# A change to a kernel

A Trainium2 kernel in raw Bass. Each change is traced through the code before it is run; then its result is given, and at the end why.

## The inputs

From the reference program:

~~~python
kernel_name = 'mk_gnn_preln_d2_gnn_r16_b816f7'
~~~

The reference program's inputs, by name, type and shape:

~~~text
x: float32 [6250, 128]
src: int32 [206250]
dst: int32 [206250]
L0_gnn_W_enc: float32 [128, 128]
L0_gnn_b_enc: float32 [128]
L0_gnn_msg_W1: float32 [2, 128, 256]
L0_gnn_msg_b1: float32 [2, 128]
L0_gnn_msg_W2: float32 [2, 128, 128]
L0_gnn_msg_b2: float32 [2, 128]
L0_gnn_upd_W: float32 [2, 128, 256]
L0_gnn_upd_b: float32 [2, 128]
L0_gnn_ln_g: float32 [2, 128]
L0_gnn_ln_b: float32 [2, 128]
L0_gnn_W_out: float32 [128, 128]
L0_gnn_b_out: float32 [128]
L1_gnn_Wl: float32 [3, 128, 128]
L1_gnn_bl: float32 [3, 128]
L1_gnn_Wr: float32 [3, 128, 128]
~~~

## The kernel

This version passes the check below. Parts that the changes do not touch are left out, as marked.

~~~python
from contextlib import ExitStack
import concourse.bass as bass
from concourse import mybir
F32 = mybir.dt.float32
BF16 = mybir.dt.bfloat16
F16 = mybir.dt.float16
I32 = mybir.dt.int32
U8 = mybir.dt.uint8
F32R = mybir.dt.float32r
ALU = mybir.AluOpType
ACT = mybir.ActivationFunctionType
AX = mybir.AxisListType.X
N = 6250
E = 206250
D = 128
# ... lines 16 to 24 left out
CP = 2
CROW = CP * D
# ... lines 27 to 30 left out
CELL = 128
GROUP = 4
PAIRED = NT // 2
# ... lines 34 to 41 left out
BEGIN = [sum(MARKED[:n]) for n in range(BATCH + 1)]
# ... lines 43 to 47 left out
RG = 4
# ... lines 49 to 55 left out
GW = 32
KS = (NT + 3) // 4
HALVES = [list(range(0, 6)), list(range(6, KS))]
SPARE = KS - 1
SPARE_J = 3
BAND = GW // 2
FULL = NT // 4
VISIT = [len(ks) for ks in HALVES]
SLOT = [0, 1, 2, 0, 1, 2, 3]
SPAN = [3, 4]
# ... lines 66 to 92 left out
        self.eng, self.sem, self.base, self.k, self.i, self.per = eng, sem, 0, 0, None, 0
# ... lines 94 to 104 left out
        self.base, self.k, self.i, self.per = self.base + self.k, 0, i, per
# ... lines 106 to 108 left out
def build(nc, x, src, dst, W_enc, b_enc, msg_W1, msg_b1, msg_W2, msg_b2, upd_W, upd_b, ln_g, ln_b,
          W_out, b_out, Wl, bl, Wr, out):
    with ExitStack() as ctx:
# ... lines 112 to 115 left out
        table_dram = [nc.dram_tensor(f"table_{n}", [N, CROW], F16, kind="Internal").ap() for n in "ab"]
        sums_dram = [nc.dram_tensor(f"sums_{u}", [N + P, W], F32, kind="Internal").ap() for u in range(2)]
        rows_dram = nc.dram_tensor("rows_of_h", [N, LP * D], F16, kind="Internal").ap()
        nodes_dram = nc.dram_tensor("nodes_of_h", [N, D], F32, kind="Internal").ap()
        far_dram = nc.dram_tensor("rows_far", [N, CROW], F16, kind="Internal").ap()
        cells_dram = nc.dram_tensor("cells_kept", [PAIRED, 128, 2 * NT * 126], F16, kind="Internal").ap()
        slots_dram = [nc.dram_tensor(f"slots_turned_{n}", [NT + 2, KS, RG * CELL], dt, kind="Internal").ap() for n, dt in (("from", F16), ("to", U8))]
        regroup_dram = nc.dram_tensor("slots_regrouped", [128, 2, RG, NT * KS], BF16, kind="Internal").ap()
        stack_dram = nc.dram_tensor("rows_stacked", [RG * GW, NT, CROW], F16, kind="Internal").ap()
# ... lines 125 to 134 left out
        TABQ = tabf[:, 0:NT * 2 * D].bitcast(F16).rearrange("p (n t e) -> p n t e", n=2, t=NT)
        TABH = tabf[0:P, 0:NT * 2 * D].bitcast(F16).rearrange("p (n t c d) -> p n t c d", n=2, t=NT, c=CP)
        TABL = tabf[0:P, 0:NT * LP * D // 2].bitcast(F16).rearrange("p (t c d) -> p t c d", t=NT, c=LP)
# ... lines 138 to 152 left out
        before = sb("before", [P, P])
# ... lines 154 to 171 left out
        ones_bf = sb("ones_bf", [128, 128], BF16)
        ident_bf = sb("ident_bf", [128, 128], BF16)
        ident_h = sb("ident_h", [128, 128], F16)
        growth = sb("growth", [128, 3])
        unscale = sb("unscale", [128, L0])
        below_bf = sb("below_bf", [128, 128], BF16)
        col1 = sb("col1", [128, 128], BF16)
        row1 = sb("row1", [128, 1])
        band = sb("band", [128, BOTH], BF16)
        in_band = sb("in_band", [128, 1])
        tilec = sb("tilec", [128, 2, NT + 2])
        junk = sb("junk", [P, 1])
        zrow = sb("zrow", [P, W])
        to_slots = sb("to_slots", [128, RG, NT + 1, KS], BF16)
        row32 = sb("row32", [CP * GW, 1])
        colg = sb("colg", [128, 126], BF16)
        ovidx = sb("ovidx", [128, PAIRED + 1], I32)
        ovto = sb("ovto", [128, NT])
        ovcur = sb("ovcur", [128, 2], I32)
        ovrow = sb("ovrow", [128, LP * D], F16)
        ovone = sb("ovone", [128, 2, 126], F16)
        lo = sb("lo", [1, RG * (NT + 2)])
        loi = sb("loi", [1, RG * (NT + 2)], I32)
        placed = sb("placed", [128, 2])
        missing = sb("missing", [1, 2])
        missingi = sb("missingi", [1, 1], I32)
        arena_words = 11808
        STAGE_USED = 2 * 2 * 128 + 3 * 2 * D + 3 * 2 * 2 * D + 3 * 2 * D
        STAGE_WORDS = PB * 2 * D * 4 + 4 * 128
        arena = sb("arena", [128, arena_words])
        kept_words = KEPT * 126 // 2
        KEPT_AT = 4 * 128
        assert KEPT_AT + KEPT_BUFFERS * kept_words <= arena_words and CHUNKS % KEPT_BUFFERS == 0
        def carver(memory, words):
            at = [0]
            def carve(shape, dt=F32):
                n = 1
                for k in shape[1:]:
                    n *= k
                size = (n + 1) // 2 if dt in (BF16, F16) else n
                a = memory[0:shape[0], at[0]:at[0] + size]
                at[0] += size
                assert at[0] <= words, (at[0], words)
                if dt != F32:
                    a = a.bitcast(dt)[:, 0:n]
                dims = " ".join(f"d{k}" for k in range(1, len(shape)))
                return a.rearrange(f"p ({dims}) -> p {dims}", **{f"d{k}": shape[k] for k in range(1, len(shape))})
            return carve
        carve = carver(tabf[:, 0:(NW + L0) * D], (NW + L0) * D)
        squares = carve([128, 2 * L0, D])
        bias2 = carve([1, 2 * L0, D])
        bound = carve([128, L0, D])
        raised = carve([128, L0, D])
        lifted = carve([128, L0, D])
        power = carve([128, L0, D])
        inverse = raised
        scalei = lifted.bitcast(I32)
        carve = carver(arena, STAGE_WORDS)
        hT = carve([128, 2, 2, 128])
        carve = carver(arena, STAGE_WORDS)
        aT = carve([128, 2, 2, 128])
        spread = carve([P, 3, 2, D])
        raws = carve([P, 3, 2, 2, D])
        selfm = carve([P, 3, 2, D])
        carve = carver(arena, arena_words)
        srci = carve([P, ET], I32)
        dsti = carve([P, ET], I32)
        sidx = carve([P, 2], I32)
        didx = carve([P, 2], I32)
        widx = carve([P, 2], I32)
        dcol = carve([P, 2])
        drep = carve([P, 2, P])
        same = carve([P, 2, P])
        earlier = carve([P, 2, P])
        nearl = carve([P, 2])
        wsel = carve([P, 2, 2])
        rows = carve([P, 2, 2, CP, D], F16)
        part = carve([P, 2, 2, D])
        msum = carve([P, 2, W])
        msg = carve([P, 2, W])
        carve = carver(arena, arena_words)
        toN = [carve([P, n * RG * CELL], F16) for n in SPAN]
        toE = [carve([128, n, RG, GW]) for n in SPAN]
# ... lines 255 to 261 stand in the diff
            slist[0][n] = [carve([128, 4 * RG * CELL], F16), carve([CP * GW, RG * CELL]).bitcast(U8)]
        msgs = carve([128, CELL_RING, RG, W + 1])
        cur = carve([STACKED, 2, RG, D], F16)
        carve = carver(tabf[:, NT * 2 * D:2 * half], 2 * half - NT * 2 * D)
        stack_in = [carve([CP * GW, RG, D], F16) for _ in range(2)]
        for n in range(2):
            slist[1][n] = [carve([128, 4 * RG * CELL], F16), carve([CP * GW, RG * CELL]).bitcast(U8)]
        carve = carver(arena, arena_words)
        oneE = carve([128, MARKS, max(MARKED) * GROUP, 2, 126], BF16)
        cells = carve([128, RING, GROUP, 126], F16)
        curS2 = carve([128, 2 * NT, 2, 2], BF16)
        kept = [arena[:, KEPT_AT + n * kept_words:KEPT_AT + (n + 1) * kept_words].bitcast(F16) for n in range(KEPT_BUFFERS)]
        carve = carver(Hf, NT * D)
        one_cell = carve([128, 2, COLS, NT], BF16)
        payload = carve([128, BOTH, PAY], BF16)
        one_slot1 = carve([128, COLS, CELL], BF16)
        carve = carver(AGGf, NT * W)
        one_slot0 = carve([128, COLS, CELL], BF16)
        ranks_bf = carve([128, 2, RG, RK * NT], BF16)
        prod = carve([128, COLS, NT], BF16)
        extra4 = carve([128, NT, RG, 2])
        one_slot = [one_slot0, one_slot1]
        carve = carver(tabf[:, (NW + L0) * D:half], half - (NW + L0) * D)
        from_slots = carve([128, RG, NT, KS], BF16)
        ovint = carve([128, RG, PAIRED], I32)
        squares_lin = carve([128, 2 * L1, D])
        bias2_lin = carve([1, 2, D])
        carve = carver(Hf, NT * D)
        dstl = carve([P, ET], I32)
        samp = carve([P, NT])
        carve = carver(AGGf, NT * W)
        less = carve([P, NT, RG * (NT + 2)], BF16)
        carve = carver(arena, arena_words)
        win = carve([128, 2, BOTH], I32)
        node = carve([128, 2, BOTH])
        s_of = carve([128, 2, BOTH])
        scale = carve([128, 2, BOTH])
        local = carve([128, BOTH])
        loops = carve([128, BOTH])
        inside = carve([128, 2, BOTH])
        group0 = carve([128, BOTH])
        group1 = carve([128, BOTH])
        off2 = carve([128, 2, BOTH, 2], BF16)
        to2 = carve([128, 2, BOTH, 2], BF16)
        q1 = carve([128, BOTH, 2], BF16)
        rank = carve([128, BOTH])
        selfe = carve([128, 2, BOTH])
        others = carve([128, 2, BOTH])
        selfto = carve([128, 2, BOTH])
        quot = carve([128, 2, 3, BOTH])
        first = carve([128, 2, 3, BOTH])
        keep = carve([128, BOTH])
        code = carve([128, BOTH])
        code2 = carve([128, BOTH, 2], BF16)
        one_k = carve([128, BOTH, KW], BF16)
        placing = carve([128, BOTH])
        slot0 = carve([128, BOTH])
        over = carve([128, BOTH], BF16)
        otot = carve([128, 2 * RG], BF16)
        oslot = carve([128, BOTH])
        slot1 = carve([128, BOTH, 2], BF16)
        rtot = carve([128, 2, RG, NT], BF16)
        Sb = carve([128, 2, 2, TURN_TO // RG, RG], BF16)
        filled = carve([128, RG, NT * KS])
        ovf = carve([128, RG, NT])
        b2rep = carve([D, L0 + 1, P])
        counti = carve([128, 128], I32)
        rowi = carve([128, 1], I32)
        tilei = carve([128, 2, NT + 2], I32)
        junki = carve([P, 1], I32)
        STb = carve([TURNED, 2, 2, CELL], F16)
        STu = carve([128, 2, CELL // 2], F32).bitcast(U8).rearrange("p v (u e) -> p v u e", u=2)[:, :, :, 0:CELL]
        starts_at = carve([128, RG, NT + 2])
        xn = carve([P, 2, D])
        psum = ctx.enter_context(nc.psum_tensor("psum", [128, 8, 512], F32))
        bank = [psum[:, k, :] for k in range(8)]
        psRank = psum[:, 0:RG, 0:RK * NT]
        psTot, psSlot, psTurn, psCount = bank[4], bank[5], bank[6], bank[7]
        psMsg, psA = [bank[1]] + bank[4:8], bank[2:4]
        psCell, psOver = bank[4:8], bank[7][:, 256:256 + BOTH]
# ... lines 342 to 397 left out
        g_rows = [[sem(f"general_rows_gathered{k}_{u}") for u in range(2)] for k in range(L0 + L1 - 1)]
# ... lines 399 to 405 left out
        g_add = [[sem(f"general_sums_added{k}_{u}") for u in range(2)] for k in range((L0 + L1 + 1) // 2)]
# ... lines 407 to 438 left out
        f_list = [[sem(f"cells_slot_list_loaded{w}_{n}") for n in range(2)] for w in range(2)]
# ... lines 440 to 443 left out
        f_gat = sem("cells_rows_gathered")
# ... lines 445 to 447 left out
        f_ovi = sem("cells_overflow_index_copied")
        f_over = sem("cells_overflow_rows_gathered")
        f_far = sem("cells_overflow_rows_ready_for_tiles")
# ... lines 451 to 477 left out
        def hold(eng, name, s, value):
            eng.wait_ge(s, value)
            eng.sem_inc(gate[name], 1)
# ... lines 481 to 530 left out
        def sort_sp(sp, load_weights):
# ... lines 532 to 542 left out
            with sp.Fori(2, SORTS - 1) as i:
# ... lines 544 to 546 left out
            for n, held in enumerate((from_slots, to_slots)):
                for j in range(RG):
                    sp.dma_start(regroup_dram[:, n, j].rearrange("(g r) e -> r g e", g=RG),
                                 held[j * GW:(j + 1) * GW, :, 0:NT].rearrange("r g t k -> r g (t k)")).then_inc(o_move, 16)
            for g in range(RG):
                sp.dma_start(ovidx[g * GW:(g + 1) * GW, 0:PAIRED], ovint[SPARE_J * GW:(SPARE_J + 1) * GW, g, :]).then_inc(o_move, 16)
        def sort_pool(pool, prepare_weights, scale_weights):
            step = Steps(pool, o_pool)
            def starts(m, v):
# ... lines 556 to 559 left out
                step.did(pool.tensor_scalar(f[0], s_of[:, v], float(GW), 1.0, ALU.mult, ALU.add))
# ... lines 561 to 565 left out
                a = step.did(pool.tensor_scalar(f[1], q[2], float(4 * GW), None, ALU.mult))
# ... lines 567 to 571 left out
            with pool.Fori(0, SORTS // 2 - 1) as i:
# ... lines 573 to 577 left out
        def sort_pe(pe, prepare_weights):
# ... lines 579 to 626 left out
            def turn(m, starting=False):
# ... lines 628 to 630 left out
                for u in range(2):
                    t = pe.transpose(psTurn[0:128, u * CELL // 2:(u + 1) * CELL // 2].bitcast(BF16), Sb[:, u].rearrange("p a k g -> p (a k g)"),
# ... lines 633 to 653 left out
            with pe.Fori(0, SORTS // 2 - 1) as i:
# ... lines 655 to 683 left out
        def sort_act(act, prepare_weights):
# ... lines 685 to 695 left out
            def store(m, v, at, tiles, stored):
# ... lines 697 to 699 left out
                turned = psTurn[:, 0:CELL].bitcast(BF16).rearrange("p (u e) -> p u e", u=2)
# ... lines 701 to 739 left out
            with act.Fori(0, SORTS // 2 - 1) as i:
# ... lines 741 to 764 left out
        def sort_dve(dve, input_step):
# ... lines 766 to 779 left out
            def find_cells(m, v, tiles):
# ... lines 781 to 783 left out
                dve.sem_inc(o_read, 1)
# ... lines 785 to 799 left out
                dve.sem_inc(o_s, 1)
# ... lines 801 to 818 left out
            def pick_ranks(n, u):
# ... lines 820 to 823 left out
                dve.sem_inc(o_prod, 1)
# ... lines 825 to 828 left out
            def place(m, v, starting=False):
                a = step.did(dve.scalar_tensor_tensor(out=keep, in0=rank, scalar=float(GW), in1=others[:, v], op0=ALU.is_lt, op1=ALU.mult))
# ... lines 831 to 853 left out
            def pick_and_find(m, n, v, w, tiles, starting):
# ... lines 855 to 868 left out
                dve.sem_inc(o_prod, 1)
                p = fold()
                step.after(a)
                dve.sem_inc(o_read, 1)
# ... lines 873 to 886 left out
                dve.sem_inc(o_prod, 1)
# ... lines 888 to 895 left out
                dve.sem_inc(o_s, 1)
                step.after(p)
                p = step.did(dve.scalar_tensor_tensor(out=keep, in0=rank, scalar=float(GW), in1=others[:, v], op0=ALU.is_lt, op1=ALU.mult))
# ... lines 899 to 932 left out
            def find_slots(m, starting=False):
                dve.wait_ge(o_ovr, m + 1)
                a = step.did(dve.scalar_tensor_tensor(out=oslot, in0=psOver, scalar=float(SPARE_J * GW + 1), in1=over, op0=ALU.add, op1=ALU.mult))
# ... lines 936 to 938 left out
                for u in range(2):
                    if not starting:
                        dve.wait_ge(o_perm, m * 2 + (u - 1))
                    dve.tensor_tensor(pairs(one_slot[u]), columns(col1, CELL, COLS), along(slot1[:, u * COLS:(u + 1) * COLS], CELL), ALU.is_equal
# ... lines 943 to 968 left out
            with dve.Fori(0, SORTS // 2 - 1) as i:
# ... lines 970 to 975 left out
            spare = slice(SPARE_J * GW, (SPARE_J + 1) * GW)
            step.did(dve.tensor_scalar(filled, to_slots[:, :, 0:NT].rearrange("p g t k -> p g (t k)"), 0.0, None, ALU.is_gt))
            step.did(dve.tensor_scalar(in_band[:], row1[:], float(SPARE_J * GW + BAND), None, ALU.is_le))
# ... lines 979 to 990 left out
            dve.sem_inc(o_flag, 1)
# ... lines 992 to 996 left out
        def group_done(i, k, pos, extra=0):
            return i * BODY + (BODY + k * (PAIRED * BODY + extra) + pos + 1)
# ... lines 999 to 1012 left out
        def visit_base(kk):
            return LEAD + sum(NT * VISIT[q % 2] for q in range(kk))
        def ahead(kk, lead):
            return {0: 0, 1: kk // 2, 2: 2 * kk, 3: 3 * (kk // 2)}[lead]
        def visit_done(i, kk, pos, lead=0):
            return i * VISIT[kk % 2] + (visit_base(kk) + ahead(kk, lead) + pos + 1)
        def before_visit(i, kk, pos, lead=0):
            n = VISIT[kk % 2]
            at = pos % n
            return visit_done(i, kk, pos - (n - 3 if at < 3 else 3 if at < 6 else n), lead)
        def part_of(at):
            return 0 if at < 3 else 1
        def part_end(kk, half):
            return 2 if half == 0 else VISIT[kk % 2] - 1
# ... lines 1027 to 1036 left out
        def cells_sp(sp, l):
            def lists(kk, w, half, at, free):
# ... lines 1039 to 1041 left out
                for a, rows in ((0, 128), (1, CP * GW)):
                    sp.dma_start(slist[w][half][a][0:rows, 0:(k1 - k0) * RG * CELL], slots_dram[a][at, k0:k1, :]
                                 .rearrange("o k e -> o (k e)").to_broadcast([rows, (k1 - k0) * RG * CELL])).then_inc(f_list[w][half], 16)
            def stack(w, at, free):
                sp.wait_ge(f_cur[1], free)
                for c in range(CP):
                    sp.dma_start(stack_in[w][c * GW:(c + 1) * GW], stack_dram[:, at, c * D:(c + 1) * D].rearrange("(g i) o d -> (o i) g d", g=RG)).then_inc(f_stk[w], 16)
# ... lines 1049 to 1055 left out
            for c in range(NB_LOOPS):
# ... lines 1057 to 1059 left out
                for a, b in ((0, WIDE), (WIDE, P)):
                    sp.dma_start(far_dram.rearrange("(p t) d -> p t d", p=P)[a:b, c * TB:(c + 1) * TB, :].rearrange("p t d -> p (t d)"),
# ... lines 1062 to 1067 left out
            for h in range(2):
                kk = 2 * l + h
                def ask(i, w):
                    for half in range(2):
                        lists(kk, 1 - w, half, bass.ds(i * 2 + (w + 2), 1), i * 4 + part_done(kk, w - 1, half))
                        if half == 0:
                            stack(1 - w, bass.ds(i * 2 + (w + 1), 1), i * 2 + (1 + tiles_before(kk, True) + w))
                def pair(i):
                    for w in range(2):
                        ask(i, w)
                if h:
                    with sp.Fori(0, NT // 2 - 1) as i:
                        pair(i)
                else:
                    for half in range(2):
                        lists(kk, 0, half, slice(3, 4), part_done(kk, 0, half))
                        if half == 0:
                            stack(0, slice(2, 3), 2 + tiles_before(kk, True))
                    with sp.Fori(1, TB * (NB_LOOPS - 1) // 2 - 1) as i:
                        pair(i)
                    sp.wait_ge(f_stack[2], 16 * (l + 1))
                    with sp.Fori(TB * (NB_LOOPS - 1) // 2 - 1, NT // 2 - 1) as i:
                        pair(i)
                for half in range(2):
                    lists(kk, 1, half, slice(NT, NT + 1), part_done(kk, NT - 3, half))
                    if half == 0:
                        stack(1, slice(NT - 1, NT), 1 + tiles_before(kk, True) + NT - 2)
                if h == 0:
                    for half in range(2):
                        lists(kk + 1, 0, half, slice(1, 2), part_done(kk, NT - 2, half))
                        if half == 0:
                            stack(0, slice(0, 1), 1 + tiles_before(kk, True) + NT - 1)
                else:
                    lists(kk, 0, 0, slice(NT, NT + 1), part_done(kk, NT - 2, 0))
                    stack(0, slice(NT - 1, NT), 1 + tiles_before(kk, True) + NT - 1)
        def linear_factors(pool):
            step = Steps(pool, s_factor)
            squared = reach[:, 0, :]
            def power_of_two(to, at, raised, lifted):
                a = step.did(pool.tensor_scalar(raised, at, 2.0 ** 23, None, ALU.mult))
                hold(pool, "pool", s_factor, a)
                a = step.did(pool.tensor_tensor(lifted, at, raised, ALU.add))
                hold(pool, "pool", s_factor, a)
                a = step.did(pool.tensor_tensor(to, lifted, raised, ALU.subtract))
                hold(pool, "pool", s_factor, a)
            hold(pool, "pool", s_norms, 5)
            step.did(pool.tensor_scalar(growing[:, L1 + 1:L1 + 3], norms[:, 2 * L1:2 * L1 + 2], 4.0 * 3.0, None, ALU.mult))
            step.did(pool.memset(growing[:, 0:1], 4.0 * D))
            a = step.did(pool.tensor_tensor(reach[:, 1, 0:2], norms[:, 0:2], norms[:, L1:L1 + 2], ALU.add))
            hold(pool, "pool", s_factor, a)
            a = step.did(pool.tensor_scalar(reach[:, 2, 0:2], reach[:, 1, 0:2], 3.0, None, ALU.mult))
            hold(pool, "pool", s_factor, a)
            for l in range(1, L1):
                a = step.did(pool.tensor_scalar(growing[:, l:l + 1], reach[:, 2, l - 1:l], growing[:, l - 1:l], growing[:, L1 + l:L1 + l + 1],
                                                ALU.mult, ALU.add))
                hold(pool, "pool", s_factor, a)
            a = step.did(pool.tensor_tensor(reach[:, 3, :], growing[:, 0:L1], widest[:], ALU.mult))
            hold(pool, "pool", s_factor, a)
            a = step.did(pool.tensor_scalar(squared, reach[:, 3, :], EPS, None, ALU.add))
            hold(pool, "pool", s_factor, a)
            power_of_two(reach[:, 3, :], squared, reach[:, 1, :], reach[:, 2, :])
            a = step.did(pool.tensor_scalar(reach[:, 4, :], reach[:, 3, :].bitcast(I32), -0.5, float((2 * (127 + TOP) + 127) << 22),
                                            ALU.mult, ALU.add))
            hold(pool, "pool", s_factor, a)
            a = step.did(pool.tensor_copy(reachi[:, 0, :], reach[:, 4, :]))
            hold(pool, "pool", s_factor, a)
            power_of_two(reach[:, 5, :], reachi[:, 0, :].bitcast(F32), reach[:, 1, :], reach[:, 2, :])
            a = step.did(pool.tensor_scalar(reach[:, 6, :], reach[:, 5, :].bitcast(I32), -1.0, float(254 << 23), ALU.mult, ALU.add))
            hold(pool, "pool", s_factor, a)
            pool.tensor_copy(reachi[:, 1, :], reach[:, 6, :]).then_inc(s_mean, 1)
            for l in range(L1):
                pool.tensor_scalar(wT[:, LIN_L + l, :], wT[:, LIN_L + l, :], reach[:, 5, l:l + 1], None, ALU.mult).then_inc(s_lin, 1)
        def scaled_means(pool):
            hold(pool, "pool", s_mean, 2)
            for l in range(L1):
                pool.tensor_scalar(invdegs[l][:, 1:NT + 1], invdeg[:], reachi[0:P, 1, l:l + 1].bitcast(F32), None, ALU.mult).then_inc(s_mean, 1)
        def cells_pool(pool, l):
            hold(pool, "pool", m_low, (l + 1) * DUOS)
            hold(pool, "pool", m_self, (l + 1) * DUOS)
            pool.memset(msgs[:, :, :, D:W], 1.0).then_inc(f_one, 1)
            linear_factors(pool) if l == 0 else scaled_means(pool)
            if l == 0:
                hold(pool, "pool", o_move, 48 * RG)
            steps = l * (1 + 2 * PAIRED)
# ... lines 1152 to 1176 stand in the diff
                n, ks = VISIT[h], HALVES[h]
                def gather(i, pos):
                    at, tile = pos % n, pos // n
                    if at in (0, 3):
                        pe.wait_ge(f_toN, i * 2 + part_done(kk, tile, part_of(at)))
                    if ks[at] == SPARE:
                        pe.wait_ge(f_far, i + (l * NT + tile + 1))
                    b, k = SLOT[at], ks[at]
                    part = part_of(at)
                    for g in range(RG):
                        here = (at - 3 * part) * RG * CELL + g * CELL
                        for p in range(CP):
                            for j in range(RG):
                                q = j * GW
                                s = 4 * k + j
                                if s < NT:
                                    fr, rows = toN[part][:, here + q:here + q + GW], TABH[:, 0, s, p, :]
                                elif j == SPARE_J:
                                    fr, rows = ident_h[:, g * GW:(g + 1) * GW], ovrows[:, p, :]
                                else:
                                    continue
                                pe.matmul(psCell[b][q:q + GW, g * D:(g + 1) * D], fr, rows, start=g == 0 and p == 0, stop=False,
                                          tile_position=(0, q), skip_group_check=True)
                        for j in range(RG):
                            q = j * GW
                            m = pe.matmul(psCell[b][q:q + GW, g * D:(g + 1) * D], toB[part][:, here + q:here + q + GW], cur[:, part, g, :],
                                          start=g == 0 and 4 * k + j >= NT and j != SPARE_J, stop=True,
                                          tile_position=(0, q), skip_group_check=True)
                    m.then_inc(f_gat, 1)
                def scatter(i, pos):
                    pe.wait_ge(f_msg, visit_done(i, kk, pos))
                    half = part_of(pos)
                    first = pos in (0, 3)
                    if first:
                        pe.wait_ge(f_toE, i * 2 + marks_done(kk, 0, half))
                    for g in range(RG):
                        q = g * GW
                        m = pe.matmul(psA[half][q:q + GW, 0:W], toE[half][:, pos - 3 * half, g, :], msgs[:, SLOT[pos], g, 0:W], start=first,
                                      stop=pos == part_end(kk, half), tile_position=(0, q), skip_group_check=True)
                    m.then_inc(f_sca, 1)
                pe.wait_ge(f_one, 4 + l)
                pe.wait_ge(f_msg, visit_base(kk))
                for pos in range(2):
                    gather(0, pos)
                with pe.Fori(0, NT) as i:
                    for pos in range(n):
                        gather(i, pos + 2)
                        scatter(i, pos)
        def cells_act(act, l):
            def own_rows(half, u, loaded, free):
                if loaded is not None:
                    act.wait_ge(f_stk[u], loaded)
                act.wait_ge(f_gat, free)
                act.copy(cur[0:CP * GW, half], stack_in[u]).then_inc(f_cur[half], 1)
            act.wait_ge(m_self, (l + 1) * DUOS)
            act.wait_ge(m_low, (l + 1) * DUOS)
            for half in range(2):
                own_rows(half, 0, 32 * (l * (NT + 1) + 1), visit_base(2 * l) + ahead(2 * l, 2))
            for h in range(2):
                kk = 2 * l + h
                n = VISIT[h]
                act.wait_ge(f_sca, visit_base(kk))
                with act.Fori(0, NT // 2) as i:
                    for w in range(2):
                        for pos in range(n):
                            if pos == 2:
                                own_rows(0, 1 - w, i * 32 + 32 * (kk * (NT // 2) + (kk // 2 if w else 0) + 1 + w), i * (2 * n) + visit_done(w, kk, 2, 2))
                            if pos == n - 1:
                                own_rows(1, 1 - w, None, i * (2 * n) + visit_done(w, kk, n - 1, 2))
                            act.wait_ge(f_gat, i * (2 * n) + visit_done(w, kk, pos, 2))
                            act.wait_ge(f_sca, i * (2 * n) + before_visit(w, kk, pos))
                            act.activation(msgs[:, SLOT[pos], :, 0:D], psCell[SLOT[pos]].rearrange("p (c d) -> p c d", d=D), ACT.Relu
                                           ).then_inc(f_msg, 1)
        def cells_dve(dve, l):
            for h in range(2):
                kk = 2 * l + h
                n = VISIT[h]
                def by_node(i, w, tile, half):
                    v = (w + tile) % 2
                    spare = kk // 2 if (v, half) == (0, 0) else 0
                    dve.wait_ge(f_list[v][half], i * 32 + 32 * (kk * (NT // 2) + spare + (w + tile) // 2 + 1))
                    dve.wait_ge(f_gat, i * (2 * n) + visit_done(w + tile - 1, kk, part_end(kk, half), 2))
                    span = slice(0, positions(kk, half) * RG * CELL)
                    dve.tensor_scalar(toN[half][:, span], slist[v][half][0][0:P, span], row1[0:P, :], None, ALU.is_equal)
                    hold(dve, "dve", f_cur[half], i * 2 + (tiles_before(kk, True) + w + tile + 1 + half))
                    dve.tensor_scalar(toB[half][0:CP * GW, span], slist[v][half][1][:, span], row32[:], None, ALU.is_equal).then_inc(f_toN, 1)
                def by_slot(i, w, tile, half):
                    count = positions(kk, half)
                    grid = [128, count, RG, GW]
                    at = slice(w + tile, w + tile + 1) if isinstance(i, int) else bass.ds(i * 2 + (w + tile), 1)
                    k0 = HALVES[h][3 * half]
                    dve.wait_ge(f_sca, i * (2 * n) + visit_done(w + tile - 1, kk, part_end(kk, half)))
                    dve.wait_ge(f_add[half], i * 2 + (kk * (NT + half) + w + tile + 1 + half))
                    dve.tensor_tensor(toE[half][:, 0:count], col1[:, 0:GW].rearrange("p (o u e) -> p o u e", o=1, u=1).to_broadcast(grid),
# ... lines 1271 to 1282 left out
                with dve.Fori(0, NT // 2) as i:
                    for w in range(2):
                        by_node(i, w, 0, 1)
                        sums(1, bass.ds(i * 2 + w, 1), i * (2 * n) + visit_done(w - 1, kk, n - 1), i * 2 + (kk * NT + w + 1))
                        by_slot(i, w, 0, 1)
                        by_node(i, w, 1, 0)
                        sums(0, bass.ds(i * 2 + (w + 1), 1), i * (2 * n) + visit_done(w, kk, 2), i * 2 + (kk * (NT + 1) + w + 2))
                        by_slot(i, w, 1, 0)
                sums(1, slice(NT, NT + 1), visit_done(NT - 1, kk, n - 1), (kk + 1) * NT + 1)
            dve.wait_ge(f_add[1], 1 + 2 * (l + 1) * (NT + 1))
            dve.wait_ge(f_add[0], 1 + 2 * (l + 1) * NT)
            dve.sem_inc(s_agg, 1)
        def kept_chunk(i, l, c):
            return i * CHUNKS + ((l - 1) * PAIRED * CHUNKS + c)
        def linear_sp(sp, l):
            if l == 0:
                with sp.Fori(0, PAIRED) as i:
# ... lines 1300 to 1303 left out
                for kept_slot in l_keep:
                    sp.wait_ge(kept_slot, 16 + 16 * (PAIRED * BODY // RING))
# ... lines 1306 to 1313 left out
            if l < L1 - 1:
                with sp.Fori(0, PAIRED) as i:
                    loads(i)
                return
            for b in range(NB_LOOPS):
                with sp.Fori(b * PER, (b + 1) * PER) as i:
# ... lines 1320 to 1323 left out
        def linear_pool(pool, l):
# ... lines 1325 to 1331 left out
            def next_index(i):
                at = slice(i, i + 1) if isinstance(i, int) else bass.ds(i, 1)
                pool.tensor_copy(ovcur[:, 0:1], ovidx[:, at]).then_inc(l_ovi, 1)
            def far_rows(i):
                hold(pool, "pool", l_ovi, i + (l * (PAIRED + 1) + 1))
                hold(pool, "pool", l_ovd[1], i + (l * PAIRED + 1))
                pool.indirect_dma_start(ovrow[:], None, rows_dram, bass.IndirectOffsetOnAxis(ap=ovcur[:, 0:1], axis=0)
# ... lines 1339 to 1348 left out
            hold(pool, "pool", l_ovi if l else f_ovi, l * (PAIRED + 1) if l else L0 * (1 + 2 * PAIRED))
            next_index(0)
            hold(pool, "pool", h_rows, 32 * NB_LOOPS * (l + 1))
            with pool.Fori(0, PAIRED) as i:
# ... lines 1353 to 1359 left out
                hold(pool, "pool", l_ovr, i * 16 + 16 * (l * PAIRED + 1))
                next_index(i + 1)
        def linear_pe(pe, l):
# ... lines 1363 to 1373 left out
            def far_total(i, u):
                pe.wait_ge(l_ovr, i * 16 + 16 * (l * PAIRED + 1))
                pe.wait_ge(l_ovo[u], i + (l * PAIRED + 1))
# ... lines 1377 to 1390 left out
            def total_kept(i, c):
                rounds = CHUNKS // KEPT_BUFFERS
                pe.wait_ge(l_load[c % KEPT_BUFFERS], i * (16 * rounds) + (16 * ((l - 1) * PAIRED * rounds + c // KEPT_BUFFERS + 1)))
# ... lines 1394 to 1404 left out
            if l:
                pe.wait_ge(s_tab, (l + 1) * NB_LOOPS)
                with pe.Fori(0, PAIRED) as i:
# ... lines 1408 to 1412 left out
            with pe.Fori(0, PAIRED) as i:
# ... lines 1414 to 1416 left out
        def linear_act(act, l):
# ... lines 1418 to 1420 left out
            with act.Fori(0, PAIRED) as i:
# ... lines 1422 to 1427 left out
        def counts_dve(dve, l):
# ... lines 1429 to 1437 left out
            def far_onehots(i, u):
                hold(dve, "dve", l_ovd[u], i + (l * PAIRED + 1))
# ... lines 1440 to 1452 left out
            def sums_kept(i, at, u, c):
                if u == 0:
                    hold(dve, "dve", l_ovd[0], i + (l * PAIRED + 2))
# ... lines 1456 to 1462 left out
            if l:
                with dve.Fori(0, PAIRED) as i:
# ... lines 1465 to 1468 left out
                sums_kept(PAIRED, slice(NT, NT + 1), 1, -1)
                dve.wait_ge(p_done, (NT + 1) * (l + 1))
                dve.sem_inc(s_agg, 1)
# ... lines 1472 to 1474 left out
            with dve.Fori(0, PAIRED) as i:
# ... lines 1476 to 1484 left out
            onehots(PAIRED, 0)
            sums(PAIRED, slice(NT, NT + 1), 1, -1)
            dve.wait_ge(p_done, (NT + 1) * (l + 1))
            dve.sem_inc(s_agg, 1)
# ... lines 1489 to 1513 left out
        def general_pool(pool, k):
# ... lines 1515 to 1523 left out
            with pool.Fori(0, PAIRS) as i:
# ... lines 1525 to 1530 left out
                for u in range(2):
                    if k >= L0:
                        pool.indirect_dma_start(part[:, u, 0, :], None, nodes_dram, bass.IndirectOffsetOnAxis(ap=sidx[:, u:u + 1], axis=0)
                                                ).then_inc(rows_got(k)[u], 16)
                        continue
                    for n in range(tables):
                        pool.indirect_dma_start(rows[:, u, n].rearrange("p c d -> p (c d)"), None, table_dram[n],
                                                bass.IndirectOffsetOnAxis(ap=(sidx, didx)[n][:, u:u + 1], axis=0)
                                                ).then_inc(rows_got(k)[u], 16)
                for u in range(2):
                    hold(pool, "pool", g_cp, i * 2 + (u + 1 + done))
                    hold(pool, "pool", g_add[k // 2][u], i * 16 + added(k))
                    pool.indirect_dma_start(sums_dram[u], bass.IndirectOffsetOnAxis(ap=widx[:, u:u + 1], axis=0),
                                            msum[:, u, :], None, compute_op=ALU.add).then_inc(g_add[k // 2][u], 16)
        def general_pe(pe, k):
            done = 2 * PAIRS * k + 2
            with pe.Fori(0, PAIRS) as i:
# ... lines 1548 to 1559 left out
        def general_act(act, k):
            done = 2 * PAIRS * k + 2
            with act.Fori(0, PAIRS) as i:
# ... lines 1563 to 1737 left out
        def first_dve(dve):
# ... lines 1739 to 1743 left out
            for unused in (toB[0], toB[1], cur):
                dve.memset(unused[CP * GW:STACKED], 0.0).then_inc(f_one, 1)
# ... lines 1746 to 1907 left out
        def general_dve(dve, step, k):
# ... lines 1909 to 1912 left out
            with dve.Fori(0, PAIRS) as i:
# ... lines 1914 to 1964 left out
        def _(sp):
# ... lines 1966 to 1978 left out
            for k, b in enumerate(columns_of):
                loads.append((cols[:, k:k + 1], b.rearrange("(d o) -> d o", o=1)))
            rows_of = [v[l] for v in (msg_b1, upd_b) for l in range(L0)] + [b_out] + [bl[l] for l in range(L1)]
            for k, b in enumerate(rows_of):
                loads.append((bias[:, k, :], b.rearrange("(o d) -> o d", o=1).to_broadcast([P, D])))
# ... lines 1984 to 2004 left out
        def _(pool):
# ... lines 2006 to 2019 left out
            for g in range(RG):
                for all_of, value in ((group0, float(g * GW)), (group1, float(min(GW, P - g * GW)))):
# ... lines 2022 to 2026 left out
            for g in range(RG):
                pool.tensor_scalar(starts_at[:, g, :], tilei[:, 0, :], float(g * GW), None, ALU.add).then_inc(s_pset, 1)
# ... lines 2029 to 2039 left out
            pool.sem_inc(s_const, 1)
            for empty in (g_msg, g_widx, g_same, g_cp, g_sum, l_agg):
                pool.sem_inc(empty, 2)
            for empty in (l_from, l_C, l_Cc, l_sum):
                pool.sem_inc(empty, BODY)
            for empty in (f_toN, f_toE, f_gat, f_msg, f_sca):
                pool.sem_inc(empty, LEAD)
            for empty in f_add + l_ovd + f_cur[1:]:
                pool.sem_inc(empty, 1)
            pool.sem_inc(o_store[1], 32)
            for stored in l_keep:
                pool.sem_inc(stored, 16)
            pool.sem_inc(l_chunk, KEPT_BUFFERS)
            pool.memset(ovidx[:, PAIRED:PAIRED + 1], 0)
# ... lines 2054 to 2110 left out
        def _(pe):
# ... lines 2112 to 2138 left out
        def _(act):
# ... lines 2140 to 2162 left out
        def _(dve):
# ... lines 2164 to 2166 left out
            for b in range(CP):
                step.did(dve.tensor_scalar(row32[b * GW:(b + 1) * GW], row1[b * GW:(b + 1) * GW], float(b * GW), None, ALU.subtract))
            for g in range(RG):
                rows = slice(g * GW, (g + 1) * GW)
                step.did(dve.tensor_scalar(colg[rows, :], col1[rows, 0:126], float(g * GW), None, ALU.subtract))
            step.last()
            for g in range(1, RG):
                step.did(dve.memset(colg[g * GW:(g + 1) * GW, g * GW - 1:g * GW], -1.0))
# ... lines 2175 to 2191 left out
def kernel(**inputs):
# ... lines 2193 to 2197 left out
    for name in _INS:
        a = np.ascontiguousarray(inputs[name])
        arrays[f"in_{name}"] = a
        args.append(nc.dram_tensor(f"in_{name}", a.shape, mybir.dt.from_np(a.dtype), kind="ExternalInput").ap())
    args.append(nc.dram_tensor("out_0", (N, D), F32, kind="ExternalOutput").ap())
    build(nc, *args)
    return run(nc, [arrays], core_ids=[0]).results[0]["out_0"]
~~~

## The check

Each version is built for the chip and then run in the instruction-level simulator with its race detector on. The run must end, and the outputs must be finite and agree with the reference within bounds. A version can fail by a data race, a semaphore race, a deadlock, NaN or inf, wrong values, a read of memory that it has not written, or a refusal by the build. The simulator fills memory that was never written with NaN and refuses most reads of bytes that still belong to an earlier tile.

## Change 1, to the kernel above

~~~diff
--- before.py
+++ after.py
@@ -255,7 +255,7 @@
         carve([128, STAGE_USED - sum(n * RG * CELL // 2 + n * RG * GW for n in SPAN)])
         toB = [carve([STACKED, n * RG * CELL], F16) for n in SPAN]
         ovrows = carve([128, CP, D], F16)
-        ovin = carve([128, CP, D], F16)
+        ovin = [carve([128, CP, D], F16) for _ in range(2)]
         carve = carver(arena[:, STAGE_WORDS:], arena_words - STAGE_WORDS)
         slist = [[None, None], [None, None]]
         for n in range(2):
@@ -1152,25 +1152,32 @@
             def next_index(t):
                 at = slice(t, t + 1) if isinstance(t, int) else bass.ds(t, 1)
                 pool.tensor_copy(ovcur[:, 0:1], ovidx[:, at]).then_inc(f_ovi, 1)
-            def ask(step):
+            def ask(n, step):
                 hold(pool, "pool", f_ovi, step)
-                pool.indirect_dma_start(ovin.rearrange("p c d -> p (c d)"), None, far_dram,
+                pool.indirect_dma_start(ovin[n].rearrange("p c d -> p (c d)"), None, far_dram,
                                         bass.IndirectOffsetOnAxis(ap=ovcur[:, 0:1], axis=0)).then_inc(f_over, 16)
+            def hand_over(i, n, more):
+                hold(pool, "pool", f_gat, i * (2 * VISIT[1]) + visit_done(-1, kk, VISIT[1] - 1, 2))
+                if more:
+                    ask(1 - n, i * 2 + (steps + 2))
+                pool.tensor_copy(ovrows, ovin[n]).then_inc(f_ovi, 1)
+                hold(pool, "pool", f_ovi, i * 2 + (steps + 3))
+                pool.sem_inc(f_far, 2)
+                if more:
+                    hold(pool, "pool", f_over, i * 16 + (l * PAIRED + 2) * 16)
+                    next_index(i + 2)
             kk = 2 * l + 1
             if l:
                 hold(pool, "pool", f_ovi, steps)
             next_index(0)
             hold(pool, "pool", f_table, 32 * NB_LOOPS * (l + 1))
-            ask(steps + 1)
-            with pool.Fori(0, PAIRED) as i:
-                hold(pool, "pool", f_over, i * 16 + (l * (PAIRED + 1) + 1) * 16)
-                next_index(i + 1)
-                hold(pool, "pool", f_gat, i * (2 * VISIT[1]) + visit_done(-1, kk, VISIT[1] - 1, 2))
-                pool.tensor_copy(ovrows, ovin).then_inc(f_ovi, 1)
-                hold(pool, "pool", f_ovi, i * 2 + (steps + 3))
-                pool.sem_inc(f_far, 2)
-                ask(i * 2 + (steps + 3))
-            hold(pool, "pool", f_over, (l + 1) * (PAIRED + 1) * 16)
+            ask(0, steps + 1)
+            hold(pool, "pool", f_over, (l * PAIRED + 1) * 16)
+            next_index(1)
+            with pool.Fori(0, PAIRED // 2) as j:
+                for n in range(2):
+                    hand_over(j * 2 + n, n, True)
+            hand_over(PAIRED - 1, 0, False)
         def cells_pe(pe, l):
             for h in range(2):
                 kk = 2 * l + h
~~~

### Trace

1. The hunks, in order.
   - Hunk 1: `ovin` becomes a list of two `[128, CP, D]` F16 tiles, carved from `arena` just before the carver restarts at `arena[:, STAGE_WORDS:]` for `slist`, `msgs` and `cur`.
   - Hunk 2a: `ask` takes a buffer number `n` and gathers from `far_dram` into `ovin[n]`, incrementing `f_over` by 16.
   - Hunk 2b: the new `hand_over(i, n, more)` waits on `f_gat`, asks for the next pair, copies `ovin[n]` to `ovrows`, raises `f_far` by 2, waits on `f_over`, and copies the index after next into `ovcur`.
   - Hunk 2c: a prologue asks for pair 0 and fetches index 1. The loop runs 12 trips of two, then one tail hand-over. The old final `f_over` hold goes.

2. Constants. `far_dram` is viewed as `(p t)` with p=P and N = 6250. `SLOT` has seven entries and `HALVES` is 0..5 and 6..KS-1, so KS = 13. With `KS = (NT + 3) // 4`, NT lies in 47..50. Dividing 6250 leaves NT = 50, P = 125. PAIRED = 25, `VISIT` = [6, 7], SPARE = 12. An odd PAIRED gives hand-overs 0..23 in the loop and 24 in the tail, 25 in all. The tail's n=0 matches 24 being even.

3. Do the `f_ovi` counts meet? Take l=0.
   - `next_index(0)` makes 1, which `ask(0, 1)` waits for. `next_index(1)` makes 2.
   - Hand-over 0: the ask holds on 0+2 = 2; the copy makes 3, held at 3; `next_index(2)` makes 4.
   - Hand-over 12: the ask holds on 26, the copy makes 27, the index makes 28.
   - Hand-over 23: the ask holds on 48, the copy makes 49, `next_index(25)` makes 50.
   - Tail: no ask; the copy makes 51, held at 24*2+3 = 51.
   
   The layer's total of 51 equals `1 + 2 * PAIRED`, so `steps` for the next layer still fits, as does the hold in `linear_pool` on `L0*(1 + 2*PAIRED)`. Column 25 of `ovidx` exists (`PAIRED + 1`) and is set by `pool.memset(ovidx[:, PAIRED:PAIRED + 1], 0)`.

4. Do the `f_over` counts meet? Gathers per layer are 1 + 24 = 25. The prologue holds on 16. Hand-over 0 has two gathers issued and holds on 32; hand-over 23 has 25 issued and holds on 400. The next layer starts at 400 and holds on 416. Only one gather is in flight at a time, so the wait cannot be met by another gather's partial increments, a mix of which the Trainium skill warns when two DMAs share a semaphore. No printed wait elsewhere uses this semaphore.

5. Is `ovcur` rewritten while a gather still reads it? `next_index(i + 2)` stands after the `f_over` hold for the gather of pair i+1, so the index has been consumed. In the prologue, `hold(pool, "pool", f_over, (l * PAIRED + 1) * 16)` stands before `next_index(1)`.

6. Is each `ovin` tile full before its copy and free before its refill, as far as Pool alone is concerned? Hand-over i copies `ovin[i % 2]`, whose gather was awaited at the end of hand-over i-1. The gather of i+1 goes into the tile copied at i-1, and that copy was awaited by the `f_ovi` hold there. Within Pool this holds for trips 0, 1, 12 and 24.

7. Is `ovrows` free when copied over? The `f_gat` hold is `i*14 + visit_done(-1, kk, 6, 2)`, which is every gather visit of pair i-1. PE's `pe.wait_ge(f_far, i + (l * NT + tile + 1))` needs 2i+1 and 2i+2 for the pair's two tiles; `sem_inc(f_far, 2)` supplies both after the copy landed. The tail supplies tiles 48 and 49. No wait cycle shows.

8. Where do the new bytes of `ovin[1]` lie? Adding up in 32-bit words from the arena's start:
   - `toN`: 768 + 1024 = 1792.
   - `toE`: 384 + 512 = 896, running total 2688.
   - Padding: STAGE_USED is 512 + 768 + 1536 + 768 = 3584, less 2688, so 896; running total 3584.
   - `toB`: 768 + 1024, running total 5376.
   - `ovrows`: 128, running total 5504.
   - `ovin[0]`: 128, running total 5632.
   - `ovin[1]`: 128, running total 5760.
   
   This carver's own limit appears to be the whole arena, 11808 words (its line is `carver(arena, arena_words)`), so its assert passes at 5760.

9. Where does the next carver begin? At STAGE_WORDS = PB*1024 + 512, with PB in a line left out. It can be bounded. After that point come `slist[0][0]` and `slist[0][1]`, 1024 + 512 words each, 3072 in all. `msgs` takes CELL_RING*4*(W+1) words: `SLOT` reaches 3, so the ring is at least 4, and `msgs[:, :, :, D:W]` needs W at least 129, so at least 2080. `cur` takes 512. That is at least 5664, and the carver's assert demands STAGE_WORDS <= 11808 - 5664 = 6144, so PB <= 5 and STAGE_WORDS <= 5632. The old layout ended at exactly 5632, which fits PB = 5 to the word.

10. The overlap. With PB = 5, `slist[0][0][0]` covers words 5632..6655 of all 128 partitions, and `ovin[1]` covers 5632..5759: the first 256 F16 entries of the slot list of even tiles, half 0. A smaller PB would overlap as well. The build has no printed assert between the two carvers.

11. Does anything order the two users? `lists` on SP loads `slist[w][half][a]` by DMA after a wait on `part_done` (an `f_toN` count), raising `f_list`. DVE's `by_node` reads `slist[v][half][0][0:P, span]` on `f_list` and `f_gat`. Pool's gather into `ovin[1]` waits on `f_gat` and `f_ovi`, and its completion goes to `f_over`, on which neither SP nor DVE waits in the printed lines.
    - First trip, second half of layer 0: Pool passes `f_gat` when all first-half visits are done, then gathers pair 1 into words 5632..5759. In the same pair, SP's `ask(0, 1)` loads tile 2's list into those words once tile 0's marks are made. Nothing puts either DMA first.
    - Pool keeps pair 1's rows there until hand-over 1, which waits for 14 more visits; tile 2's list may be loaded in that span and is read near its end. So the copy of `ovin[1]` may also race with the list write.
    - A middle trip, pair 13, repeats this. Pair 24 uses `ovin[0]`, which is clear of the lists.
    
    The Trainium skill says that nothing orders DMAs across the 16 engines and that the completion semaphore is the author's only ordering, and that semaphore is not shared here.

12. Weighing. The counts, parity, index column and tail all close. The fault is the second `ovin` tile over `slist[0][0][0]`. Wrong values would follow, since slot numbers and node rows overwrite each other, but the detector should meet the unordered writes first. The forecast is a data race in SBUF between Pool's overflow gather and the slot-list load or read.

Verdict before the run: it fails with a data race (chance of passing: 4 in 100).

### Result

The version failed with a data race.

~~~text
RaceCondition: Single-core race (core 0)
WRITE(arena) without proper synchronization with prior op WRITE(arena) that updates cells_slot_list_loaded0_0 to 848, but this WRITE only waited on cells_slot_list_loaded0_0 >= 832. Both are SDMA packets (numbered per (queue, engine) ring, over the whole run, in the order their producers registered them): prior is packets on HWDGE queue of SP (qSPDynamicHW) engines 0,1,2,3,4,5,6,7,8,9,10,11,12,13,14,15 (#767 on engine 0); current is packets on SWDGE queue 0 (qPoolDynamic) engines 0,1,2,3,4,5,6,7,8,9,10,11,12,13,14,15 (#1 on engine 0): different DMA queues, and nothing but a waited semaphore or [cut]
Prior Instruction I-819 :  SP DMACopy out=[dt.float16@arena_set+11264:[[23616, 128], [1, 1536]], R64[SP_bcreg0_lo:SP_bcreg0_hi]] in=[dt.float16@slots_turned_from_set:R[SP_tmp_817][[0, 128], [1, 1536]], R64[SP_bcreg0_lo:SP_bcreg0_hi]] queue=qSPDynamicHW mode=Copy oob_is_err=True cce_op=AluOpType.bypass single_packet=False ant_dge_precooked=True  update:S[cells_slot_list_loaded0_0]+=16
Current Instruction I-2204 :  PL DMACopy out=[dt.float16@arena_set+11264:[[23616, 128], [1, 256]]] in=[dt.float16@rows_far_set:[[256, 6250], [1, 256]], dt.int32@ovcur_set:[[2, 128], [1, 1]], R[Pool_last_index_2202]] queue=qPoolDynamic mode=Copy oob_is_err=True cce_op=AluOpType.bypass single_packet=False ant_dge_precooked=False  update:S[cells_overflow_rows_gathered]+=16
~~~

## Why change 1 failed

Another version passed the same check. Against the failing version:

~~~diff
--- before.py
+++ after.py
@@ -252,10 +252,11 @@
         carve = carver(arena, arena_words)
         toN = [carve([P, n * RG * CELL], F16) for n in SPAN]
         toE = [carve([128, n, RG, GW]) for n in SPAN]
-        carve([128, STAGE_USED - sum(n * RG * CELL // 2 + n * RG * GW for n in SPAN)])
+        ovin = [carve([128, CP, D], F16)]
+        carve([128, STAGE_USED - sum(n * RG * CELL // 2 + n * RG * GW for n in SPAN) - D])
         toB = [carve([STACKED, n * RG * CELL], F16) for n in SPAN]
         ovrows = carve([128, CP, D], F16)
-        ovin = [carve([128, CP, D], F16) for _ in range(2)]
+        ovin.append(carve([128, CP, D], F16))
         carve = carver(arena[:, STAGE_WORDS:], arena_words - STAGE_WORDS)
         slist = [[None, None], [None, None]]
         for n in range(2):
@@ -1171,13 +1172,13 @@
                 hold(pool, "pool", f_ovi, steps)
             next_index(0)
             hold(pool, "pool", f_table, 32 * NB_LOOPS * (l + 1))
-            ask(0, steps + 1)
+            ask(1, steps + 1)
             hold(pool, "pool", f_over, (l * PAIRED + 1) * 16)
             next_index(1)
             with pool.Fori(0, PAIRED // 2) as j:
                 for n in range(2):
-                    hand_over(j * 2 + n, n, True)
-            hand_over(PAIRED - 1, 0, False)
+                    hand_over(j * 2 + n, 1 - n, True)
+            hand_over(PAIRED - 1, 1, False)
         def cells_pe(pe, l):
             for h in range(2):
                 kk = 2 * l + h
~~~

The second `ovin` tile is carved past the end of its region. In 32-bit words, `toN`, `toE` and padding end at 3584, `toB` at 5376, `ovrows` at 5504, `ovin[0]` at 5632. `ovin[1]` takes 5632..5759. The message puts both writes at F16 element 11264 of `arena`, which is word 5632, so `slist[0][0][0]` starts there.

On `f_list[0][0]` each list load adds 32, so 832 is 26 loads: 25 in layer 0's first half, plus the second half's first, issued early. The step to 848 is the next load's first DMA, tile 2's list (1536 = 3 × 512 elements). Pool's 256-element gather, likely `ask(1, ...)` for pair 1, had waited only as far as 832.

The code carves `slist` from `arena[:, STAGE_WORDS:]` with no assert between the carvers. In the passing kernel the one `ovin` ended exactly at 5632. The repair's `ovin = [carve([128, CP, D], F16)]` takes 128 words of the padding and `ovin.append(...)` takes 5504..5631: the overlap is gone, a cure.

A chip is harmed too: the Trainium skill says nothing orders DMAs across engines except a waited completion semaphore, and both contents are live together.

The trace in hindsight. Steps 8 to 11 decided it, reaching the reported pair: tile 2's list load against the gather into `ovin[1]`. Step 2 is false in "NT lies in 47..50": KS = 13 with `(NT + 3) // 4` gives 49..52. NT = 50 still follows as the only divisor of 6250 there, so PAIRED = 25 stands. P and NT themselves rested on left-out lines, as did PB in step 9; the message's offset 11264 settles the start of `slist[0][0][0]` at word 5632, hence PB = 5. The further race suspected in step 11, the Pool copy from `ovin[1]` against the list write, is absent from the passing version, whose tiles both end at or below 5632.

To carry over. When a buffer is doubled inside a hand-carved arena, add up its new end in words and compare it with the start of the next carver; a carver's own limit may be the whole arena and catch nothing.
